# Graph network with one filter convolution and two mean-aggregation node layers

A Trainium2 kernel in raw Bass, and a series of changes to it. Each change is traced through the code, then its result is given.

The kernel runs three graph layers on five engine streams that are ordered only by semaphores; with the check's 6250 nodes of 128 features there are 49 node windows of 128 rows, in `NG` = 7 groups of `GW` = 7. In layer 0 the sync engine loads edge features and node windows, the tensor, scalar and vector engines form messages and sums, and gpsimd adds the sums by indirect DMA into eight copies in DRAM. The copies are loaded back group by group, gpsimd adds them in pairs, and identity matmuls in `wide(1)` finish the sum. Layers 1 and 2 gather rows through gpsimd, add them into `aggT` on the `ordered` way, and pass through a node phase whose results the sync engine stores. `two_ways` picks `ordered` or `general` by a flag; the check's inputs take `ordered`, since `general` could not end: in layer 2 `store(2, 0)` waits for `out_done0`, which needs all seven groups, before `load_copies(2, 3)` is issued.

## The inputs

The reference program's inputs, by name, type and shape:

~~~text
x: float32 [6250, 128]
src: int32 [106250]
dst: int32 [106250]
edge_attr_20: float32 [106250, 20]
edge_weight: float32 [106250]
L0_gnn_W_in: float32 [128, 128]
L0_gnn_b_in: float32 [128]
L0_gnn_Wf1: float32 [20, 128]
L0_gnn_bf1: float32 [128]
L0_gnn_Wf2: float32 [128, 128]
L0_gnn_bf2: float32 [128]
L0_gnn_Wo1: float32 [128, 128]
L0_gnn_bo1: float32 [128]
L0_gnn_Wo2: float32 [128, 128]
L0_gnn_bo2: float32 [128]
L1_gnn_Wl1: float32 [128, 128]
L1_gnn_bl1: float32 [128]
L1_gnn_Wr1: float32 [128, 128]
L1_gnn_Wl2: float32 [128, 128]
L1_gnn_bl2: float32 [128]
L1_gnn_Wr2: float32 [128, 128]
~~~

## The kernel

This version passes the check below. Parts that the changes do not touch are left out, as marked.

~~~python
from contextlib import ExitStack
import numpy as np
import concourse.bass as bass
from concourse import mybir
F32 = mybir.dt.float32
BF16 = mybir.dt.bfloat16
I32 = mybir.dt.int32
ALU = mybir.AluOpType
ACT = mybir.ActivationFunctionType
AX = mybir.AxisListType
P = 128
LOG2 = float(np.log(2.0))
CAP = 20.0
EPS = 1e-5
def gnn_program(nc, x, src, dst, edge_attr, edge_weight, W_in, b_in, Wf1, bf1, Wf2, bf2, Wo1, bo1,
                Wo2, bo2, Wl1, bl1, Wr1, Wl2, bl2, Wr2, out):
    N, F = x.shape
    E, K = edge_attr.shape
    assert F == P
    T = -(-E // P)
    U = 8
    Q = -(-T // (4 * U)) * U
    NI = Q // U
    TP = 4 * Q
    NW = -(-N // P)
    GW = 7
    NG = NW // GW
    NP = NW * P
    AW = NP + P
    SL = -(-T // P)
    TC = SL * P
    FULLT = E // P
    REST = E - FULLT * P
    FULLQ = E // (4 * P)
    RESTQ = E - FULLQ * 4 * P
    C = 4
    assert NW == NG * GW and N % P and SL == GW and TC >= TP and REST and FULLQ == Q - 1 and C == 4
    def internal(name, shape, dt=F32):
        return nc.dram_tensor(name, shape, dt, kind="Internal").ap()
# ... lines 40 to 44 left out
    with ExitStack() as ctx:
        def sb(name, shape, dt=F32):
            return ctx.enter_context(nc.sbuf_tensor(name, shape, dt))
        def sem(name):
            return ctx.enter_context(nc.semaphore(name))
# ... lines 50 to 81 left out
        NB = 5
# ... lines 83 to 106 left out
        yv = sb("yv", [P, 2, GW, F])
        stats = sb("stats", [P, NW, 6])
        mv = sb("mv", [P, NW, 2])
        rs = sb("rs", [P, 4, NW])
        rcnt = sb("rcnt", [P, 2, NW])
        flat = ring[:, :, :, :].rearrange("p u j f -> p (u j f)")
        yT = rows[:, :, :, :].rearrange("p u j f -> p (u j f)")[:, 0:GW * F].rearrange("p (w f) -> p w f", f=F)
        gT = sums[:, :, :, :].rearrange("p b j f -> p (b j f)")[:, 0:GW * F]
        nS = act_buf[:, :, :].rearrange("p b c -> p (b c)")[:, 0:2 * GW * F].rearrange("p (b c) -> p b c", b=2)
        def copies(l):
            return [v[:, 0:C * GW * F].rearrange("p (k w f) -> p k w f", k=C, f=F) for v in (flat, aggT, root)[:2 if l else 3]]
        nT = aggT[:, 4 * GW * F:5 * GW * F]
        def te(v):
            return v.rearrange("p (s e) -> p s e", e=P)
        dst_i, src_i, ew_te, dst_te, src_te, rel_te, diff = (root[:, k * TC:(k + 1) * TC] for k in range(7))
        dst_i, src_i = dst_i.bitcast(I32), src_i.bitcast(I32)
        valid, edge_no = (nS[:, k, :] for k in range(2))
        viol = yv[:, 0].rearrange("p w f -> p (w f)")
        rel_bf = yv[:, 1].rearrange("p w f -> p (w f)")[:, 0:TC // 2].bitcast(BF16)
        xT = flat[:, 0:GW * P]
        h_sb = aggT
        bias3 = flat[0:3, 1024:1024 + NB * F].rearrange("r (n f) -> r n f", f=F)
        bres = [flat[0:3, 1664 + k * NB * F:1664 + (k + 1) * NB * F].rearrange("r (n f) -> r n f", f=F) for k in range(2)]
        bpart = [flat[0:3, 2944 + k * 320:2944 + (k + 1) * 320].bitcast(BF16).rearrange("r (n f) -> r n f", f=F) for k in range(3)]
        ps = ctx.enter_context(nc.psum_tensor("ps", [P, 8, 512], F32))
        def wide(k):
            return ps[:, 2 * k:2 * k + 2, :].rearrange("p b c -> p (b c)")
        def windows(v):
            return v.rearrange("p (w f) -> p w f", f=F)
        s = {n: sem(n) for n in """te_loads w_loads x_pad pads consts chainp chainv chaina zeroed zero_stored
# ... lines 137 to 139 left out
            z2_ready spread_ready rows_psum rows_sb x_ready same_ready other_ready add_idx_ready
            sums_ready sums_sb adds_begun quads_begun loads_begun idx_staged spare_ready
            hist_ready hist_used cnt_ready hot_ready1 hot_ready2 agg_ready1 agg_ready2 acc_done1 acc_done2
            agg_clear1 agg_clear2""".split()}
        x_loaded = [sem(f"x_loaded{g}") for g in range(NG)]
        f_loaded = [sem(f"f_loaded{u}") for u in range(U)]
        arrived = [sem(f"arrived{u}") for u in range(U)]
        windows_loaded = [sem(f"windows_loaded{u}") for u in range(U)]
        added = [[sem(f"added{b}_{j}") for j in range(C)] for b in range(2)]
        of_layers = {"stored0 stored1 copies_loaded0 copies_loaded1 copies_loaded2 pairs_summed copies_summed agg_sb": (0, 1, 2),
                     "nt_psum nt_soft ssp out_psum sum_done": (0,),
                     "var_done rstd": (0, 2),
                     "scale_done out_done0 out_done1": (2,),
                     "rows_psum row_done": (1, 2),
                     "y_done yt_psum yt_sb root_psum root_done": (0, 1)}
        node = [{n: sem(f"{n}_{l}") for ns, ls in of_layers.items() if l in ls for n in ns.split()} for l in range(3)]
        block = ctx.enter_context(nc.Block())
        STAGED = 2 * NI + 1
        def edge_steps(eng, skew, step):
            for u in range(U):
                step(0, u)
            with eng.Fori(1, NI) as i:
                for u in range(U):
                    step(i, u)
            for u in range(skew):
                step(NI, u)
        def back(i, u, k):
            d = u - k
            i, u = i + d // U, d % U
            if isinstance(i, int) and not 0 <= i < NI:
                return None
            return i, u, i * U + u
        def later(q, n):
            return not isinstance(q, int) or q >= n
        def wait_added(eng, k, v, q, base, ago, accumulators=range(C)):
            if base or later(q, 2 + 2 * ago):
                for j in accumulators:
                    eng.wait_ge(added[v % 2][j], 16 * (base // 2 + k * (U // 2) + v // 2 - ago))
        def load_firsts(eng, regs, q):
            eng.load(regs, first_row[0:1, bass.ds(4 * q, 4)])
            return [eng.snap(r, min_val=0, max_val=NP - P) for r in regs]
        def two_ways(eng, ordered, general, chain=(0,)):
            eng.wait_ge(s["flag_ready"], 1)
            way = eng.alloc_register("way")
            eng.load([way], flag[0:1, 0:1])
            with eng.If_eq(way, 1):
                before = chain[0]
                ordered()
            with eng.Else():
                if chain[0] != before:
                    chain[0] = before
                general()
        def normalise(eng, h):
            for w in range(h * GW, (h + 1) * GW):
                y = root[:, w * F:(w + 1) * F]
                ins = eng.tensor_scalar(y, y, mv[:, w, 0:1], rs[:, 2, w:w + 1], ALU.subtract, ALU.mult)
            return ins
        def all_stored(eng, n, extra=0):
            eng.wait_ge(n["stored0"], 16 * (NG - NG // 2 + extra))
            eng.wait_ge(n["stored1"], 16 * (NG // 2))
        @block.sync
        def _(sp):
# ... lines 202 to 227 left out
            load_te(ew_te, edge_weight)
            for g in range(1, NG):
                load_x(g)
            for t, d in ((wf2, Wf2), (wo1, Wo1), (wo2, Wo2), (wraw[:, 0, :], Wl1),
                         (wraw[:, 1, :], Wr1), (wraw[:, 2, :], Wl2), (wraw[:, 3, :], Wr2), (wf1[0:K, :], Wf1)):
                sp.dma_start(t[:, :], d).then_inc(s["w_loads"], 16)
            sp.dma_start(wf1[K:K + 1, :], bf1.rearrange("(a f) -> a f", a=1)).then_inc(s["w_loads"], 16)
            sp.dma_start(bo1c[:, :], bo1.rearrange("(f a) -> f a", a=1), allow_slow_non_contiguous=True).then_inc(s["w_loads"], 16)
            sp.wait_ge(s["zeroed"], 1)
            sp.wait_ge(s["te_ready"], 1)
            for a in acc_dram[0]:
                sp.dma_start(a.rearrange("(p w) f -> p (w f)", p=P), aggT[:, :]).then_inc(s["zero_stored"], 16)
            sp.dma_start(h_dram[NP:AW, :], aggT[:, 0:F]).then_inc(s["zero_stored"], 16)
            sp.wait_ge(s["rel_sb"], 1)
            sp.dma_start(rel_dram.rearrange("(s t e) -> t s e", t=P, e=P), te(rel_bf)).then_inc(s["rel_stored"], 16)
            for g in range(NG):
                sp.wait_ge(s["h_sb"], g + 1)
                sp.dma_start(h_dram[g * GW * P:(g + 1) * GW * P, :].rearrange("(w p) f -> p w f", p=P),
                             windows(h_sb[:, g * GW * F:(g + 1) * GW * F])).then_inc(s["h_stored"], 16)
            f_v = edge_attr[0:FULLQ * 4 * P, :].rearrange("(q p a) k -> p q (a k)", p=P, a=4)
            regs = [sp.alloc_register(f"sp_first{j}") for j in range(4)]
            def load_features(q, u):
                if later(q, U):
                    sp.wait_ge(s["ft_ready"], q - U + 2)
                    sp.sem_inc(s["loads_begun"], 1)
                if isinstance(q, int) and q == FULLQ - 1:
                    fp, e0 = RESTQ // 4, FULLQ * 4 * P
                    sp.dma_start(f_sb[:, u, :], f_v[:, q, :]).then_inc(s["f_rest"], 16)
                    sp.dma_start(f_sb[fp:fp + 1, u + 1, 0:(RESTQ % 4) * K],
                                 edge_attr[e0 + 4 * fp:E, :].rearrange("(p a) k -> p (a k)", p=1)).then_inc(s["f_rest"], 16)
                    sp.wait_ge(s["f_rest"], 32)
                    sp.dma_start(f_sb[0:fp, u + 1, :], edge_attr[e0:e0 + 4 * fp, :].rearrange("(p a) k -> p (a k)", a=4)).then_inc(f_loaded[u], 16)
                else:
                    sp.dma_start(f_sb[:, u:u + 2, :], f_v[:, bass.ds(q, 2), :]).then_inc(f_loaded[u], 16)
            def load_keys(q, u, keys, base=0):
                if base or later(q, 4):
# ... lines 264 to 268 left out
                sp.dma_start(dest[:, 0:n], row).then_inc(s[f"key_loaded{u // 2 % 2}"], 16)
            def sp_steps(step):
                for u in range(U):
                    step(0, u)
# ... lines 273 to 277 left out
            def ordered0(i, u):
# ... lines 279 to 284 left out
                    row = rel_dram[bass.ds(q * 4 * P, 8 * P)].rearrange("(a e) -> a e", a=1).broadcast_to([P, 8 * P])
                    sp.dma_start(rel_row[:, u % 4:u % 4 + 2, :].rearrange("p a e -> p (a e)"), row
                                 ).then_inc(s[f"rel_loaded{u // 2 % 2}"], 16)
                    load_keys(q, u, src)
                firsts = load_firsts(sp, regs, q)
                if later(q, U):
                    sp.wait_ge(s["rows_psum"], q - U + 1)
                sp.sem_inc(s["loads_begun"], 1)
                for j in range(4):
                    sp.dma_start(ring[:, u, j, :], h_dram[bass.ds(firsts[j], P), :]).then_inc(windows_loaded[u], 16)
            def general_edges(l):
                def step(i, u):
                    q = i * U + u
                    if u % 2 == 0:
                        if l == 0:
                            load_features(q, u)
                        load_keys(q, u, dst if l else src, l * Q)
                sp_steps(step)
            def store(l, h):
                n = node[l]
                w0 = h * GW
                if l == 2:
                    sp.wait_ge(n[f"out_done{h % 2}"], h // 2 + 1)
                else:
                    sp.wait_ge(n["y_done"], h + 1)
                rows_out = (x_sb[:, :, :], windows(root[:, :]), windows(root[:, :]))[l]
                if l < 2:
                    target = (x1_dram, h1_dram)[l]
                    sp.dma_start(target[w0 * P:(w0 + GW) * P, :].rearrange("(w p) f -> p w f", p=P),
                                 rows_out[:, w0:w0 + GW, :]).then_inc(n[f"stored{h % 2}"], 16)
                else:
                    full = min(GW, NW - 1 - w0)
                    sp.dma_start(out[w0 * P:(w0 + full) * P, :].rearrange("(w p) f -> p w f", p=P),
                                 rows_out[:, w0:w0 + full, :]).then_inc(n[f"stored{h % 2}"], 16)
                    if full < GW:
                        sp.dma_start(out[(NW - 1) * P:N, :], rows_out[0:N - (NW - 1) * P, w0 + full, :]).then_inc(n[f"stored{h % 2}"], 16)
            def load_copies(l, g):
                n = node[l]
                for b in range(2):
                    t, places = 2 * g + b, copies(l)
                    if t >= len(places):
                        sp.wait_ge(n["copies_summed"], t - len(places) + 1)
                    for k in range(C):
                        sp.dma_start(places[t % len(places)][:, k], acc_dram[l][C * b + k][g * GW * P:(g + 1) * GW * P, :]
                                     .rearrange("(w p) f -> p w f", p=P)).then_inc(n[f"copies_loaded{t % len(places)}"], 16)
            def node_traffic(l, summed):
                n = node[l]
                if summed:
                    for a in added[0] + added[1]:
                        sp.wait_ge(a, 16 * Q // 2 * (l + 1))
                    load_copies(l, 0)
                for g in range(NG + 1):
                    if summed and g + 1 < NG:
                        load_copies(l, g + 1)
                    if g:
                        store(l, g - 1)
            def ordered():
                sp.wait_ge(s["h_stored"], 16 * NG)
                sp.wait_ge(s["zero_stored"], 16 * (2 * C + 1))
                sp.wait_ge(s["rel_stored"], 16)
                sp.wait_ge(s["first_ready"], 1)
                sp_steps(ordered0)
                node_traffic(0, True)
                node_traffic(1, False)
                node_traffic(2, False)
            def general():
                sp.wait_ge(s["zeroed"], 2)
                for a in acc_dram[1] + acc_dram[2]:
                    sp.dma_start(a.rearrange("(p w) f -> p (w f)", p=P), aggT[:, :]).then_inc(s["zero_stored"], 16)
                general_edges(0)
                node_traffic(0, True)
                general_edges(1)
                node_traffic(1, True)
                general_edges(2)
                node_traffic(2, True)
            two_ways(sp, ordered, general)
            all_stored(sp, node[2], 1)
        @block.gpsimd
        def _(pool):
            def const(ins):
                ins.then_inc(s["chainp"], 1)
                const.n += 1
                pool.wait_ge(s["chainp"], const.n)
            const.n = 0
            const(nc.gpsimd.memset(prev_i[:, :], 0))
            nc.gpsimd.memset(root[:, 0:3 * TC].bitcast(I32), 0).then_inc(s["pads"], 1)
            const(nc.gpsimd.memset(ident[:, :], 0.0))
            const(nc.gpsimd.affine_select(out=ident[:, :], in_=ident[:, :], compare_op=ALU.not_equal, fill=1.0,
# ... lines 373 to 382 left out
            def gather(table, i, u, ring_free, staged0):
                q = i * U + u
                if u % 4 == 0:
                    pool.wait_ge(s["idx_staged"], staged0 + 2 * i + u // 4 + 1)
                if later(q, U):
                    pool.wait_ge(ring_free[0], ring_free[1] + q - U + 1)
                pool.sem_inc(s["quads_begun"], 1)
                for j in range(4):
                    nc.gpsimd.indirect_dma_start(
                        out=ring[:, u, j, :], out_offset=None, in_=table[:, :],
                        in_offset=bass.IndirectOffsetOnAxis(ap=idx_stage[:, u // 4, 4 * (u % 4) + j:4 * (u % 4) + j + 1], axis=0),
                    ).then_inc(arrived[u], 16)
            def add(l, k, v, q, base):
                pool.wait_ge(s["add_idx_ready"], base + q + 1)
                pool.wait_ge(s["sums_sb"], base + q + 1)
                for j in range(C):
                    wait_added(pool, k, v, q, base, 0, [j])
                    pool.sem_inc(s["adds_begun"], 1)
                    nc.gpsimd.indirect_dma_start(
                        out=acc_dram[l][C * (v % 2) + j][:, :],
                        out_offset=bass.IndirectOffsetOnAxis(ap=add_idx[:, v % 4, j:j + 1], axis=0),
                        in_=sums[:, v % 4, j, :], in_offset=None, compute_op=ALU.add,
                    ).then_inc(added[v % 2][j], 16)
            def sum_pairs(l):
                n, places = node[l], copies(l)
                for t in range(2 * NG):
                    c = places[t % len(places)]
                    pool.wait_ge(n[f"copies_loaded{t % len(places)}"], 16 * C * (t // len(places) + 1))
                    nc.gpsimd.tensor_tensor(c[:, 0:2], c[:, 0:2], c[:, 2:4], ALU.add).then_inc(n["pairs_summed"], 1)
            def normalise_odd_groups():
                n = node[2]
                pool.wait_ge(n["scale_done"], 1)
                for h in range(1, NG, 2):
                    normalise(nc.gpsimd, h).then_inc(n["out_done1"], 1)
            def ordered():
                pool.wait_ge(s["zero_stored"], 16 * (2 * C + 1))
                edge_steps(pool, 0, lambda i, u: add(0, i, u, i * U + u, 0))
                sum_pairs(0)
                for l, table in ((1, x1_dram), (2, h1_dram)):
                    all_stored(pool, node[l - 1])
                    edge_steps(pool, 0, lambda i, u: gather(table, i, u, (s[f"agg_ready{l}"], 0), STAGED * (l - 1)))
                normalise_odd_groups()
            def general():
                pool.wait_ge(s["zero_stored"], 16 * (6 * C + 1))
                pool.wait_ge(s["h_stored"], 16 * NG)
                for l, table in enumerate((h_dram, x1_dram, h1_dram)):
                    if l:
                        all_stored(pool, node[l - 1])
                    def step(i, u):
                        if back(i, u, 0):
                            gather(table, i, u, (s["sums_ready"], l * Q), STAGED * l)
                        c = back(i, u, 3)
                        if c:
                            add(l, *c, l * Q)
                    edge_steps(pool, 3, step)
                    sum_pairs(l)
                normalise_odd_groups()
            two_ways(pool, ordered, general)
        @block.scalar
        def _(act):
            chain = [0]
            def link(ins):
                chain[0] += 1
                ins.then_inc(s["chaina"], 1)
                act.wait_ge(s["chaina"], chain[0])
            for g in range(NG + 1):
                if g < NG:
                    act.wait_ge(s["xt_psum"], g + 1)
                    if g >= 1:
                        act.wait_ge(s["h_psum"], g)
                    nc.scalar.copy(xT, wide(g % 2)[:, 0:GW * P]).then_inc(s["xt_sb"], 1)
                if g >= 1:
                    act.wait_ge(s["h_psum"], g)
                    if g == 1:
                        act.wait_ge(s["zero_stored"], 16 * (2 * C + 1))
                    if g == 1:
                        act.wait_ge(s["zeroed"], 1)
                    nc.scalar.copy(h_sb[:, (g - 1) * GW * F:g * GW * F], wide(2 + (g - 1) % 2)[:, 0:GW * F]).then_inc(s["h_sb"], 1)
            for n, t in enumerate((src_idx, dst_idx, weight, slot)):
                act.wait_ge(s["te_psum"], n + 1)
                nc.scalar.copy(t[:, :], wide(n % 2)[:, 0:TC]).then_inc(s["te_sb"], 1)
            act.wait_ge(s["first_psum"], 1)
            nc.scalar.copy(first_row[:, :], wide(2)[0:1, 0:TC]).then_inc(s["first_ready"], 1)
            def stage(table, i, half, round0, seen0):
                if seen0 or later(i, 1):
                    for u in range(4 * half, 4 * half + 4):
                        act.wait_ge(arrived[u], 64 * (round0 + i))
                nc.scalar.copy(idx_stage[:, half, :], table[:, bass.ds(i * 32 + 16 * half, 16)]).then_inc(s["idx_staged"], 1)
            def stage_steps(table, round0, seen0):
                def step(i, u):
                    if u == 4:
                        stage(table, i + 1, 0, round0, seen0)
                    if u == 0 and later(i, 1):
                        stage(table, i, 1, round0, seen0)
                return step
# ... lines 478 to 498 left out
            def keep_sums(k, v, q, base):
                act.wait_ge(s["sums_ready"], base + q + 1)
                wait_added(act, k, v, q, base, 1)
                nc.scalar.copy(sums[:, v % 4], ps[:, 5 + v % 2, :].rearrange("p (j f) -> p j f", f=F)).then_inc(s["sums_sb"], 1)
            def ordered0(i, u):
                c = back(i, u, 5)
# ... lines 505 to 508 left out
                if c:
                    _, v, q = c
                    act.wait_ge(s["rows_psum"], q + 1)
                    if later(q, 4):
                        act.wait_ge(s["sums_ready"], q - 3)
                    nc.scalar.copy(rows[:, v % 4], ps[:, 7, :].rearrange("p (j f) -> p j f", f=F)).then_inc(s["rows_sb"], 1)
            def general_step(l):
                stages = stage_steps(src_idx if l else dst_idx, NI * l, l > 0)
                def step(i, u):
                    c = back(i, u, 4)
                    if c:
                        keep_sums(*c, l * Q)
                    if l == 0:
                        radial(i, u)
                    if back(i, u, 0):
                        stages(i, u)
                return step
            def node_phase(l, summed):
                n = node[l]
                for g in range(NG + 1):
                    if summed and g < NG:
                        act.wait_ge(n["copies_summed"], 2 * (g + 1))
                        if g >= 1:
                            act.wait_ge(n["nt_psum" if l == 0 else "rows_psum"], g)
                        nc.scalar.copy(gT, wide(1)[:, 0:GW * F]).then_inc(n["agg_sb"], 1)
                    if l == 0 and g < NG:
                        act.wait_ge(n["nt_psum"], g + 1)
                        if g >= 1:
                            act.wait_ge(n["ssp"], g)
                        v = wide(2)[:, 0:GW * F]
                        link(nc.scalar.activation(nT, v, ACT.Relu, bias=cap_bo1[:, :], scale=-1.0))
                        link(nc.scalar.activation(nT, nT, ACT.Exp, bias=cap_col[:, :], scale=-1.0))
                        nc.scalar.activation(nT, nT, ACT.Ln, bias=half_col[:, :], scale=0.5).then_inc(n["nt_soft"], 1)
                    h = g - 1
                    if l == 0 and h >= 0:
                        inverse_deviation(n, h, GW)
                if l == 2:
                    inverse_deviation(n, NG - 1, NW)
# ... lines 547 to 549 left out
                nc.scalar.activation(rs[:, 1, 0:c], rs[:, 0, 0:c], ACT.Exp, scale=-0.5).then_inc(n["rstd"], 1)
            def roots(l):
                n = node[l]
                for h in range(NG):
                    act.wait_ge(n["yt_psum"], h + 1)
                    if h >= 1:
                        act.wait_ge(n["root_psum"], h)
                    nc.scalar.copy(yT.rearrange("p w f -> p (w f)"), wide(1)[:, 0:GW * F]).then_inc(n["yt_sb"], 1)
                    act.wait_ge(n["root_psum"], h + 1)
                    if l == 1 and h == 0:
                        all_stored(act, n)
                    nc.scalar.copy(root[:, h * GW * F:(h + 1) * GW * F], wide(3)[:, 0:GW * F]).then_inc(n["root_done"], 1)
            def ordered():
                act.wait_ge(s["te_sb"], 4)
                edge_steps(act, 5, ordered0)
                stage(src_idx, 0, 0, 0, False)
                stage(src_idx, 0, 1, 0, False)
                node_phase(0, True)
                roots(0)
                edge_steps(act, 0, stage_steps(src_idx, 0, False))
                next_first(1)
                node_phase(1, False)
                roots(1)
                edge_steps(act, 0, stage_steps(src_idx, NI, True))
                node_phase(2, False)
            def next_first(rounds):
                for half in range(2):
                    for u in range(4 * half, 4 * half + 4):
                        act.wait_ge(arrived[u], 64 * NI * rounds)
                    act.wait_ge(s["idx_staged"], STAGED * rounds + half)
                    nc.scalar.copy(idx_stage[:, half, :], src_idx[:, 16 * half:16 * half + 16]).then_inc(s["idx_staged"], 1)
            def general():
                act.wait_ge(s["te_sb"], 4)
                stage(dst_idx, 0, 0, 0, False)
                stage(dst_idx, 0, 1, 0, False)
                edge_steps(act, 4, general_step(0))
                next_first(1)
                node_phase(0, True)
                roots(0)
                edge_steps(act, 4, general_step(1))
                next_first(2)
                node_phase(1, True)
                roots(1)
                edge_steps(act, 4, general_step(2))
                node_phase(2, True)
            two_ways(act, ordered, general, chain)
        @block.vector
        def _(dve):
            chain = [0]
            def then_chain(ins):
                chain[0] += 1
                ins.then_inc(s["chainv"], 1)
            def link(ins):
                then_chain(ins)
                dve.wait_ge(s["chainv"], chain[0])
            nc.vector.memset(x_sb[:, NW - 1, :], 0.0).then_inc(s["x_pad"], 1)
            nc.vector.memset(aggT[:, :], 0.0).then_inc(s["zeroed"], 1)
            for t, value in ((cap_col[:, :], CAP), (half_col[:, :], 0.5), (eps_col[:, :], EPS), (ones3[:, :], 1.0), (fT[:, :, :], 1.0)):
                then_chain(nc.vector.memset(t, value))
# ... lines 609 to 622 left out
            then_chain(nc.vector.tensor_scalar(cap_bo1[:, :], bo1c[:, :], -1.0, CAP, ALU.mult, ALU.add))
            nc.vector.tensor_scalar(bo1_log2[:, :], bo1c[:, :], -LOG2, None, ALU.add).then_inc(s["bias_ready"], 1)
            dve.wait_ge(s["te_loads"], 16 * (9 + SL))
            then_chain(nc.vector.tensor_scalar(valid, edge_no, float(E), None, ALU.is_lt))
# ... lines 627 to 647 left out
            def end_with_minus_one(t):
                link(nc.vector.tensor_scalar(t[:, FULLT:FULLT + 1], t[:, FULLT:FULLT + 1], tail_col[:, 0:1], tail_col[:, 1:2], ALU.mult, ALU.add))
                link(nc.vector.memset(t[:, FULLT + 1:TC], -1.0))
            def make_spare(col):
                link(nc.vector.tensor_scalar(spare[:, :], col[:, :], -1.0, tail_col[:, 2:3], ALU.mult, ALU.add))
# ... lines 653 to 658 left out
            def late_tables():
                dve.wait_ge(s["te_sb"], 4)
                hi = dst_hi[:, :].bitcast(I32)
                lo = dst_lo[:, :].bitcast(I32)
                link(nc.vector.tensor_copy(dst_col[:, :], dst_idx[:, :]))
                link(nc.vector.tensor_scalar(hi, dst_idx[:, :], 7, None, ALU.arith_shift_right))
                link(nc.vector.tensor_scalar(lo, dst_idx[:, :], P - 1, None, ALU.bitwise_and))
                link(nc.vector.tensor_copy(dst_hi[:, :], hi))
                link(nc.vector.tensor_copy(dst_lo[:, :], lo))
                end_with_minus_one(dst_lo)
                end_with_minus_one(dst_col)
                end_with_minus_one(slot)
# ... lines 671 to 733 left out
            def ordered12(l):
                hot_ready, agg_ready, acc_done = s[f"hot_ready{l}"], s[f"agg_ready{l}"], s[f"acc_done{l}"]
                def step(i, u):
                    c = back(i, u, 0)
                    if c:
                        _, v, q = c
                        if later(q, 2):
                            dve.wait_ge(agg_ready, q - 1)
                        for j in range(4):
                            ins = nc.vector.tensor_scalar(hot[:, v % 2, j, :], iota_row[:, :], slot[:, bass.ds(4 * q + j, 1)],
                                                          None, ALU.is_equal)
                        ins.then_inc(hot_ready, 1)
                        if l == 1:
                            histogram(v, q, dst_lo, dst_hi)
                    c = back(i, u, 1)
                    if c:
                        _, v, q = c
                        firsts = load_firsts(dve, dve_regs, q)
                        dve.wait_ge(agg_ready, q + 1)
                        for j in range(4):
                            if j or later(q, 1):
                                dve.wait_ge(acc_done, 4 * q + j)
                            a = aggT[:, bass.ds(firsts[j], P)]
                            nc.vector.tensor_tensor(a, ps[:, 5 + v % 2, j * P:(j + 1) * P], a, ALU.add).then_inc(acc_done, 1)
                edge_steps(dve, 1, step)
            def moments(yw, w0):
# ... lines 760 to 771 left out
            def node_phase0():
                n = node[0]
                for g in range(NG + 1):
                    if g < NG:
                        dve.wait_ge(n["nt_soft"], g + 1)
                        if g >= 2:
                            dve.wait_ge(n["out_psum"], g - 1)
                        nc.vector.scalar_tensor_tensor(nS[:, g % 2, :], wide(2)[:, 0:GW * F], bo1_log2[:, :], nT,
                                                       ALU.add, ALU.max).then_inc(n["ssp"], 1)
                    h = g - 1
                    if h >= 0:
                        xw, yw = x_sb[:, h * GW:(h + 1) * GW, :], yv[:, h % 2]
                        dve.wait_ge(n["out_psum"], h + 1)
                        nc.vector.tensor_tensor(yw, windows(wide(0)[:, 0:GW * F]), xw, ALU.add).then_inc(n["sum_done"], 1)
                        dve.wait_ge(n["sum_done"], h + 1)
                        moments(yw, 0).then_inc(n["var_done"], 1)
                        dve.wait_ge(n["rstd"], h + 1)
                        link(newton(GW))
                        for j in range(GW):
                            ins = nc.vector.tensor_scalar(xw[:, j, :], yw[:, j, :], mv[:, j, 0:1], rs[:, 2, j:j + 1],
                                                          ALU.subtract, ALU.mult)
                        ins.then_inc(n["y_done"], 1)
                        dve.wait_ge(n["y_done"], h + 1)
            def node_phase(l):
                n = node[l]
                for h in range(NG):
                    yw = windows(root[:, h * GW * F:(h + 1) * GW * F])
                    dve.wait_ge(n["rows_psum"], h + 1)
                    for j in range(GW):
                        w = h * GW + j
                        ins = nc.vector.scalar_tensor_tensor(yw[:, j, :], wide(2 * (h % 2))[:, j * F:(j + 1) * F], rcnt[:, 1, w:w + 1],
                                                             yw[:, j, :], ALU.mult, ALU.add)
                    ins.then_inc(n["row_done"], 1)
                    dve.wait_ge(n["row_done"], h + 1)
                    if l == 1:
                        nc.vector.tensor_scalar(yw, yw, 0.0, None, ALU.max).then_inc(n["y_done"], 1)
                    else:
                        link(nc.vector.scalar_tensor_tensor(yw, yw, 0.0, x_sb[:, h * GW:(h + 1) * GW, :], ALU.max, ALU.add))
                        moments(yw, h * GW).then_inc(n["var_done"], 1)
                if l == 2:
                    dve.wait_ge(n["rstd"], 1)
                    newton(NW).then_inc(n["scale_done"], 1)
                    dve.wait_ge(n["scale_done"], 1)
                    for h in range(0, NG, 2):
                        normalise(nc.vector, h).then_inc(n["out_done0"], 1)
            def clear_agg(l):
                dve.wait_ge(node[l]["rows_psum" if l else "copies_summed"], NG if l else 2 * NG)
                if l == 0:
                    dve.wait_ge(node[0]["ssp"], NG)
                nc.vector.memset(aggT[:, :], 0.0).then_inc(s[f"agg_clear{l + 1}"], 1)
                dve.wait_ge(s[f"agg_clear{l + 1}"], 1)
            def ordered():
                late_tables()
                edge_steps(dve, 3, ordered0)
                node_phase0()
                clear_agg(0)
                ordered12(1)
                counts()
                node_phase(1)
                clear_agg(1)
                ordered12(2)
                node_phase(2)
            def general():
                dve.wait_ge(s["h_stored"], 16 * NG)
                nc.vector.memset(aggT[:, :], 0.0).then_inc(s["zeroed"], 1)
                late_tables()
                general_edges(0)
                node_phase0()
                make_spare(dst_col)
                general_edges(1)
                counts()
                node_phase(1)
                general_edges(2)
                node_phase(2)
            def general_edges(l):
                def step(i, u):
                    if l == 0:
                        ssp(i, u)
                    c = back(i, u, 2)
                    if c:
                        k, v, q = c
                        equal_keys(k, v, q, dst_col if l else src_col, l * Q)
                        if l == 1:
                            histogram(v, q, dst_lo, dst_hi)
                        if l == 0:
                            dve.wait_ge(arrived[v], 64 * (k + 1))
                            messages(v, q, ring[:, v])
                edge_steps(dve, 2, step)
            two_ways(dve, ordered, general, chain)
        @block.tensor
        def _(pe):
# ... lines 863 to 871 left out
            for g in range(NG):
                pe.wait_ge(x_loaded[g], 16 if g < NG - 1 else 32)
                if g >= 2:
                    pe.wait_ge(s["xt_sb"], g - 1)
# ... lines 876 to 881 left out
                if g >= 2:
                    pe.wait_ge(s["h_sb"], g - 1)
                hp = wide(2 + g % 2)
                bias(hp[:, 0:GW * F], 0)
# ... lines 886 to 888 left out
                ins.then_inc(s["h_psum"], 1)
            pe.wait_ge(s["h_sb"], NG)
            pe.wait_ge(s["te_ready"], 1)
            nc.tensor.matmul(ps[:, 6, 0:2], ones[:, :], flag_f[:, 0:2], start=True, stop=True).then_inc(s["flag_psum"], 1)
            for n, v in enumerate((src_te, dst_te, ew_te, rel_te)):
                if n >= 2:
# ... lines 895 to 945 left out
            def ordered0(i, u):
                radial(i, u)
                c = back(i, u, 2)
                if c:
                    k, v, q = c
                    pe.wait_ge(s["spread_ready"], q + 1)
                    pe.wait_ge(windows_loaded[v], 64 * (k + 1))
                    if later(q, 1):
                        pe.wait_ge(s["rows_sb"], q)
# ... lines 955 to 969 left out
            def ordered12(l):
                hot_ready, agg_ready, acc_done = s[f"hot_ready{l}"], s[f"agg_ready{l}"], s[f"acc_done{l}"]
                def step(i, u):
                    q = i * U + u
                    pe.wait_ge(hot_ready, q + 1)
                    if later(q, 2):
                        pe.wait_ge(acc_done, 4 * (q - 1))
                    pe.wait_ge(arrived[u], 64 * (NI * (l - 1) + i + 1))
                    for j in range(4):
                        ins = nc.tensor.matmul(ps[:, 5 + u % 2, j * P:(j + 1) * P], ring[:, u, j, :], hot[:, u % 2, j, :],
                                               start=True, stop=True)
                    ins.then_inc(agg_ready, 1)
                    if l == 1:
                        count(u, q)
                edge_steps(pe, 0, step)
                pe.wait_ge(acc_done, TP)
            def general_edges(l):
                def step(i, u):
                    if l == 0:
                        radial(i, u)
                    c = back(i, u, 3)
                    if c:
                        k, v, q = c
                        if l == 0:
                            pe.wait_ge(s["x_ready"], q + 1)
                        else:
                            pe.wait_ge(arrived[v], 64 * (NI * l + k + 1))
                        if l == 1:
                            count(v, q)
                        sum_keys(v, q, l * Q, ring[:, v])
                edge_steps(pe, 3, step)
            def node_phase(l, summed):
                n = node[l]
                for g in range(NG + 1):
                    if summed and g < NG:
                        if g >= 1:
                            pe.wait_ge(n["agg_sb"], g)
                        for b in range(2):
                            t, places = 2 * g + b, copies(l)
                            pe.wait_ge(n["pairs_summed"], t + 1)
                            for j in range(GW):
                                for k in range(2):
                                    ins = nc.tensor.matmul(wide(1)[:, j * P:(j + 1) * P], places[t % len(places)][:, k, j, :], ident[:, :],
                                                           start=b == 0 and k == 0 and j % 4 == 0, stop=b == 1 and k == 1,
                                                           skip_group_check=True)
                            ins.then_inc(n["copies_summed"], 1)
                        pe.wait_ge(n["agg_sb"], g + 1)
                    if l == 0 and g < NG:
                        if g >= 1:
                            pe.wait_ge(n["ssp"], g)
                        nc.tensor.matmul(wide(2)[:, 0:512], wo1[:, :], gT[:, 0:512], start=True, stop=True)
                        nc.tensor.matmul(wide(2)[:, 512:GW * F], wo1[:, :], gT[:, 512:GW * F], start=True, stop=True).then_inc(n["nt_psum"], 1)
                    if l and g < NG:
                        if g >= 2:
# ... lines 1024 to 1031 left out
                    if l == 0 and 0 <= h < NG:
# ... lines 1033 to 1039 left out
                        ins.then_inc(n["out_psum"], 1)
            def roots(l, summed):
                n = node[l]
                if summed:
                    pe.wait_ge(n["agg_sb"], NG)
                for h in range(NG):
                    pe.wait_ge(n["y_done"], h + 1)
# ... lines 1047 to 1064 left out
            def ordered():
                edge_steps(pe, 4, ordered0)
                node_phase(0, True)
                roots(0, True)
                ordered12(1)
                node_phase(1, False)
                roots(1, False)
                ordered12(2)
                node_phase(2, False)
            def general():
                for l in range(3):
                    general_edges(l)
                    node_phase(l, True)
                    if l < 2:
                        roots(l, True)
            two_ways(pe, ordered, general)
_INS = ["x", "src", "dst", "edge_attr_20", "edge_weight"] + [f"L0_gnn_{n}" for n in (
    "W_in", "b_in", "Wf1", "bf1", "Wf2", "bf2", "Wo1", "bo1", "Wo2", "bo2")] + [
    f"L1_gnn_{n}" for n in ("Wl1", "bl1", "Wr1", "Wl2", "bl2", "Wr2")]
def kernel(**inputs):
# ... lines 1085 to 1088 left out
    for name in _INS:
        a = np.ascontiguousarray(inputs[name])
        arrays[f"in_{name}"] = a
        args.append(nc.dram_tensor(f"in_{name}", a.shape, mybir.dt.from_np(a.dtype), kind="ExternalInput").ap())
    shape = inputs["x"].shape
    args.append(nc.dram_tensor("out_0", shape, F32, kind="ExternalOutput").ap())
# ... lines 1095 to 1098 left out
~~~

## The check

Each version is built for the chip and then run in the instruction-level simulator with its race detector on. The run must end, and the outputs must be finite and agree with the reference within bounds. A version can fail by a data race (a PSUM bank conflict among them), a semaphore race, a deadlock, NaN or inf, wrong values, a read of memory that it has not written, or a refusal by the build. The simulator fills memory that was never written with NaN and refuses most reads of bytes that still belong to an earlier tile.

## Change 1, to the kernel above

This one passes the check and is taken as given; a later change starts from it.

~~~diff
--- before.py
+++ after.py
@@ -124,7 +124,10 @@
         viol = yv[:, 0].rearrange("p w f -> p (w f)")
         rel_bf = yv[:, 1].rearrange("p w f -> p (w f)")[:, 0:TC // 2].bitcast(BF16)
         xT = flat[:, 0:GW * P]
-        h_sb = aggT
+        h_places = [v[:, k * GW * F:(k + 1) * GW * F] for v in (
+            rows[:, :, :, :].rearrange("p u j f -> p (u j f)"), hot[:, :, :, :].rearrange("p u j f -> p (u j f)"),
+            sums[:, :, :, :].rearrange("p b j f -> p (b j f)"), key_row[:, :, :].rearrange("p u e -> p (u e)").bitcast(F32))
+            for k in range(2)][0:NG]
         bias3 = flat[0:3, 1024:1024 + NB * F].rearrange("r (n f) -> r n f", f=F)
         bres = [flat[0:3, 1664 + k * NB * F:1664 + (k + 1) * NB * F].rearrange("r (n f) -> r n f", f=F) for k in range(2)]
         bpart = [flat[0:3, 2944 + k * 320:2944 + (k + 1) * 320].bitcast(BF16).rearrange("r (n f) -> r n f", f=F) for k in range(3)]
@@ -234,7 +237,6 @@
             sp.dma_start(wf1[K:K + 1, :], bf1.rearrange("(a f) -> a f", a=1)).then_inc(s["w_loads"], 16)
             sp.dma_start(bo1c[:, :], bo1.rearrange("(f a) -> f a", a=1), allow_slow_non_contiguous=True).then_inc(s["w_loads"], 16)
             sp.wait_ge(s["zeroed"], 1)
-            sp.wait_ge(s["te_ready"], 1)
             for a in acc_dram[0]:
                 sp.dma_start(a.rearrange("(p w) f -> p (w f)", p=P), aggT[:, :]).then_inc(s["zero_stored"], 16)
             sp.dma_start(h_dram[NP:AW, :], aggT[:, 0:F]).then_inc(s["zero_stored"], 16)
@@ -243,7 +245,7 @@
             for g in range(NG):
                 sp.wait_ge(s["h_sb"], g + 1)
                 sp.dma_start(h_dram[g * GW * P:(g + 1) * GW * P, :].rearrange("(w p) f -> p w f", p=P),
-                             windows(h_sb[:, g * GW * F:(g + 1) * GW * F])).then_inc(s["h_stored"], 16)
+                             windows(h_places[g])).then_inc(s["h_stored"], 16)
             f_v = edge_attr[0:FULLQ * 4 * P, :].rearrange("(q p a) k -> p q (a k)", p=P, a=4)
             regs = [sp.alloc_register(f"sp_first{j}") for j in range(4)]
             def load_features(q, u):
@@ -328,16 +330,16 @@
                         sp.dma_start(places[t % len(places)][:, k], acc_dram[l][C * b + k][g * GW * P:(g + 1) * GW * P, :]
                                      .rearrange("(w p) f -> p w f", p=P)).then_inc(n[f"copies_loaded{t % len(places)}"], 16)
             def node_traffic(l, summed):
-                n = node[l]
                 if summed:
                     for a in added[0] + added[1]:
                         sp.wait_ge(a, 16 * Q // 2 * (l + 1))
                     load_copies(l, 0)
-                for g in range(NG + 1):
-                    if summed and g + 1 < NG:
-                        load_copies(l, g + 1)
-                    if g:
-                        store(l, g - 1)
+                lead = NG if l == 2 else 1
+                for g in range(1, NG + lead):
+                    if summed and g < NG:
+                        load_copies(l, g)
+                    if g >= lead:
+                        store(l, g - lead)
             def ordered():
                 sp.wait_ge(s["h_stored"], 16 * NG)
                 sp.wait_ge(s["zero_stored"], 16 * (2 * C + 1))
@@ -348,7 +350,6 @@
                 node_traffic(1, False)
                 node_traffic(2, False)
             def general():
-                sp.wait_ge(s["zeroed"], 2)
                 for a in acc_dram[1] + acc_dram[2]:
                     sp.dma_start(a.rearrange("(p w) f -> p (w f)", p=P), aggT[:, :]).then_inc(s["zero_stored"], 16)
                 general_edges(0)
@@ -453,11 +454,7 @@
                     nc.scalar.copy(xT, wide(g % 2)[:, 0:GW * P]).then_inc(s["xt_sb"], 1)
                 if g >= 1:
                     act.wait_ge(s["h_psum"], g)
-                    if g == 1:
-                        act.wait_ge(s["zero_stored"], 16 * (2 * C + 1))
-                    if g == 1:
-                        act.wait_ge(s["zeroed"], 1)
-                    nc.scalar.copy(h_sb[:, (g - 1) * GW * F:g * GW * F], wide(2 + (g - 1) % 2)[:, 0:GW * F]).then_inc(s["h_sb"], 1)
+                    nc.scalar.copy(h_places[g - 1], wide(2 + (g - 1) % 2)[:, 0:GW * F]).then_inc(s["h_sb"], 1)
             for n, t in enumerate((src_idx, dst_idx, weight, slot)):
                 act.wait_ge(s["te_psum"], n + 1)
                 nc.scalar.copy(t[:, :], wide(n % 2)[:, 0:TC]).then_inc(s["te_sb"], 1)
@@ -832,8 +829,6 @@
                 ordered12(2)
                 node_phase(2)
             def general():
-                dve.wait_ge(s["h_stored"], 16 * NG)
-                nc.vector.memset(aggT[:, :], 0.0).then_inc(s["zeroed"], 1)
                 late_tables()
                 general_edges(0)
                 node_phase0()
~~~

## Change 2, to the kernel above

~~~diff
--- before.py
+++ after.py
@@ -113,8 +113,7 @@
         yT = rows[:, :, :, :].rearrange("p u j f -> p (u j f)")[:, 0:GW * F].rearrange("p (w f) -> p w f", f=F)
         gT = sums[:, :, :, :].rearrange("p b j f -> p (b j f)")[:, 0:GW * F]
         nS = act_buf[:, :, :].rearrange("p b c -> p (b c)")[:, 0:2 * GW * F].rearrange("p (b c) -> p b c", b=2)
-        def copies(l):
-            return [v[:, 0:C * GW * F].rearrange("p (k w f) -> p k w f", k=C, f=F) for v in (flat, aggT, root)[:2 if l else 3]]
+        copies = [v[:, 0:C * GW * F].rearrange("p (k w f) -> p k w f", k=C, f=F) for v in (flat, aggT)]
         nT = aggT[:, 4 * GW * F:5 * GW * F]
         def te(v):
             return v.rearrange("p (s e) -> p s e", e=P)
@@ -146,7 +145,7 @@
         arrived = [sem(f"arrived{u}") for u in range(U)]
         windows_loaded = [sem(f"windows_loaded{u}") for u in range(U)]
         added = [[sem(f"added{b}_{j}") for j in range(C)] for b in range(2)]
-        of_layers = {"stored0 stored1 copies_loaded0 copies_loaded1 copies_loaded2 pairs_summed copies_summed agg_sb": (0, 1, 2),
+        of_layers = {"stored0 stored1 copies_loaded0 copies_loaded1 copies_summed agg_sb": (0, 1, 2),
                      "nt_psum nt_soft ssp out_psum sum_done": (0,),
                      "var_done rstd": (0, 2),
                      "scale_done out_done0 out_done1": (2,),
@@ -234,7 +233,6 @@
             sp.dma_start(wf1[K:K + 1, :], bf1.rearrange("(a f) -> a f", a=1)).then_inc(s["w_loads"], 16)
             sp.dma_start(bo1c[:, :], bo1.rearrange("(f a) -> f a", a=1), allow_slow_non_contiguous=True).then_inc(s["w_loads"], 16)
             sp.wait_ge(s["zeroed"], 1)
-            sp.wait_ge(s["te_ready"], 1)
             for a in acc_dram[0]:
                 sp.dma_start(a.rearrange("(p w) f -> p (w f)", p=P), aggT[:, :]).then_inc(s["zero_stored"], 16)
             sp.dma_start(h_dram[NP:AW, :], aggT[:, 0:F]).then_inc(s["zero_stored"], 16)
@@ -321,12 +319,11 @@
             def load_copies(l, g):
                 n = node[l]
                 for b in range(2):
-                    t, places = 2 * g + b, copies(l)
-                    if t >= len(places):
-                        sp.wait_ge(n["copies_summed"], t - len(places) + 1)
+                    if g:
+                        sp.wait_ge(n["copies_summed"], 2 * g - 1 + b)
                     for k in range(C):
-                        sp.dma_start(places[t % len(places)][:, k], acc_dram[l][C * b + k][g * GW * P:(g + 1) * GW * P, :]
-                                     .rearrange("(w p) f -> p w f", p=P)).then_inc(n[f"copies_loaded{t % len(places)}"], 16)
+                        sp.dma_start(copies[b][:, k], acc_dram[l][C * b + k][g * GW * P:(g + 1) * GW * P, :]
+                                     .rearrange("(w p) f -> p w f", p=P)).then_inc(n[f"copies_loaded{b}"], 16)
             def node_traffic(l, summed):
                 n = node[l]
                 if summed:
@@ -403,12 +400,6 @@
                         out_offset=bass.IndirectOffsetOnAxis(ap=add_idx[:, v % 4, j:j + 1], axis=0),
                         in_=sums[:, v % 4, j, :], in_offset=None, compute_op=ALU.add,
                     ).then_inc(added[v % 2][j], 16)
-            def sum_pairs(l):
-                n, places = node[l], copies(l)
-                for t in range(2 * NG):
-                    c = places[t % len(places)]
-                    pool.wait_ge(n[f"copies_loaded{t % len(places)}"], 16 * C * (t // len(places) + 1))
-                    nc.gpsimd.tensor_tensor(c[:, 0:2], c[:, 0:2], c[:, 2:4], ALU.add).then_inc(n["pairs_summed"], 1)
             def normalise_odd_groups():
                 n = node[2]
                 pool.wait_ge(n["scale_done"], 1)
@@ -417,7 +408,6 @@
             def ordered():
                 pool.wait_ge(s["zero_stored"], 16 * (2 * C + 1))
                 edge_steps(pool, 0, lambda i, u: add(0, i, u, i * U + u, 0))
-                sum_pairs(0)
                 for l, table in ((1, x1_dram), (2, h1_dram)):
                     all_stored(pool, node[l - 1])
                     edge_steps(pool, 0, lambda i, u: gather(table, i, u, (s[f"agg_ready{l}"], 0), STAGED * (l - 1)))
@@ -435,7 +425,6 @@
                         if c:
                             add(l, *c, l * Q)
                     edge_steps(pool, 3, step)
-                    sum_pairs(l)
                 normalise_odd_groups()
             two_ways(pool, ordered, general)
         @block.scalar
@@ -1005,12 +994,11 @@
                         if g >= 1:
                             pe.wait_ge(n["agg_sb"], g)
                         for b in range(2):
-                            t, places = 2 * g + b, copies(l)
-                            pe.wait_ge(n["pairs_summed"], t + 1)
+                            pe.wait_ge(n[f"copies_loaded{b}"], 16 * C * (g + 1))
                             for j in range(GW):
-                                for k in range(2):
-                                    ins = nc.tensor.matmul(wide(1)[:, j * P:(j + 1) * P], places[t % len(places)][:, k, j, :], ident[:, :],
-                                                           start=b == 0 and k == 0 and j % 4 == 0, stop=b == 1 and k == 1,
+                                for k in range(C):
+                                    ins = nc.tensor.matmul(wide(1)[:, j * P:(j + 1) * P], copies[b][:, k, j, :], ident[:, :],
+                                                           start=b == 0 and k == 0 and j % 4 == 0, stop=b == 1 and k == C - 1,
                                                            skip_group_check=True)
                             ins.then_inc(n["copies_summed"], 1)
                         pe.wait_ge(n["agg_sb"], g + 1)
~~~

The change removes `sum_pairs`, lets the tensor engine add all four copies by identity matmuls, keeps two copy buffers for every layer, and drops a `te_ready` wait. Two things are to be checked: whether the `copies_summed` and `copies_loaded` thresholds keep each load and its matmuls apart in `copies[b]`, and whether the `start` flags make `wide(1)` accumulate all eight copies exactly once.

Each `load_copies(l, g)` issues four DMAs into `copies[b]`, adding 4 × 16 = 64 to `copies_loaded{b}`, and the tensor engine waits for the full `16 * C * (g + 1)`. The last matmul of a set raises `copies_summed`; set b of group g - 1 is number 2g - 1 + b, the value that the next load into `copies[b]` awaits. The Trainium skill's page "TensorE: Matmul & The Clock Gate" says that matmuls complete in program order, so no load overtakes a read, and no later DMA can fill an earlier count. `nT` starts at column 3584 of `aggT`, where `copies[1]` ends.

`wide(1)` is banks 2 and 3. `start` is set only at b = 0, k = 0 and j = 0 or 4, the first matmul in each bank. By the Trainium skill's page "PSUM — Partial Sum Buffer" it clears the bits of the whole bank, so every slice is overwritten by its first matmul and then takes seven more: 2 × 4 = 8 copies, once each. The next group's matmuls wait for `agg_sb`.

The tensor engine waits for `te_ready` itself, and the DMAs right behind the dropped wait read only `aggT`, which `zeroed` orders. Without `sum_pairs`, gpsimd's gathers into `ring` still wait for `all_stored`, whose stores need `y_done` for all groups and so every matmul that reads `flat`.

Verdict: it passes the check.

Result: the version passed the check.

## Change 3, on top of change 1

~~~diff
--- before.py
+++ after.py
@@ -159,9 +159,11 @@
         block = ctx.enter_context(nc.Block())
         STAGED = 2 * NI + 1
         def edge_steps(eng, skew, step):
-            for u in range(U):
-                step(0, u)
-            with eng.Fori(1, NI) as i:
+            peeled = 1
+            for i in range(peeled):
+                for u in range(U):
+                    step(i, u)
+            with eng.Fori(peeled, NI) as i:
                 for u in range(U):
                     step(i, u)
             for u in range(skew):
@@ -334,12 +336,11 @@
                     for a in added[0] + added[1]:
                         sp.wait_ge(a, 16 * Q // 2 * (l + 1))
                     load_copies(l, 0)
-                lead = NG if l == 2 else 1
-                for g in range(1, NG + lead):
-                    if summed and g < NG:
-                        load_copies(l, g)
-                    if g >= lead:
-                        store(l, g - lead)
+                for g in range(NG + 1):
+                    if summed and g + 1 < NG:
+                        load_copies(l, g + 1)
+                    if g:
+                        store(l, g - 1)
             def ordered():
                 sp.wait_ge(s["h_stored"], 16 * NG)
                 sp.wait_ge(s["zero_stored"], 16 * (2 * C + 1))
~~~

The change writes the first iteration of `edge_steps` through a `peeled` constant of one and gives `node_traffic` a single loop that loads group `g + 1` before storing group `g - 1` in all layers. Two things are to be checked: whether no `out_done` wait in `store` on an executed way needs a `load_copies` issued after it, and whether `edge_steps` still covers each iteration exactly once.

`ordered` calls `node_traffic(2, False)`. With `summed` False the loop issues no `load_copies`, only `store(2, 0)` to `store(2, 6)`, so no `out_done` wait has a load behind it. `general` would stop at `store(2, 0)`, ahead of `load_copies(2, 3)`, exactly as the kernel above would; the check's inputs take `ordered`.

Layer 0 is the one summed layer there, and its stores wait for `y_done`. The vector engine raises `y_done` to h + 1 in trip h + 1, behind `nt_soft` at h + 2 for h below 6, which needs the copies of group h + 1. By `store(0, h)` every load up to group h + 2, or the last one, is issued. `load_copies(0, g + 1)` fills sets 2g + 2 and 2g + 3 of three places and waits for `copies_summed` at 2g and 2g + 1, sets of groups g - 1 and g, whose loads stand earlier. The printed waits on `stored0` and `stored1` come after `sum_pairs(0)` or later.

`peeled` is 1, so `edge_steps` emits `step(0, u)` for eight u, then `Fori` from 1 to `NI`: each iteration once.

Verdict: it passes the check.

Result: the version passed the check.

## Change 4, to the kernel above

~~~diff
--- before.py
+++ after.py
@@ -234,7 +234,6 @@
             sp.dma_start(wf1[K:K + 1, :], bf1.rearrange("(a f) -> a f", a=1)).then_inc(s["w_loads"], 16)
             sp.dma_start(bo1c[:, :], bo1.rearrange("(f a) -> f a", a=1), allow_slow_non_contiguous=True).then_inc(s["w_loads"], 16)
             sp.wait_ge(s["zeroed"], 1)
-            sp.wait_ge(s["te_ready"], 1)
             for a in acc_dram[0]:
                 sp.dma_start(a.rearrange("(p w) f -> p (w f)", p=P), aggT[:, :]).then_inc(s["zero_stored"], 16)
             sp.dma_start(h_dram[NP:AW, :], aggT[:, 0:F]).then_inc(s["zero_stored"], 16)
~~~

The change removes the sync engine's wait on `te_ready` ahead of the DMAs that write zeros from `aggT` to `acc_dram[0]` and the tail of `h_dram`. Two things are to be checked: whether `zeroed` and `zero_stored` alone keep `aggT` zero and unwritten while those DMAs read it, and whether no later access relied on `te_ready` being ordered through the sync engine or `zero_stored`.

The vector engine's memset of `aggT` raises `zeroed` to 1, and the sync engine still waits for that. Eight DMAs into `acc_dram[0]` and one into `h_dram[NP:AW, :]` follow, adding 9 × 16 = 144 to `zero_stored`. `h_sb` is `aggT`, and the scalar engine's first copy into it, at `g == 1`, waits for `16 * (2 * C + 1)`, also 144. All nine reads have therefore ended before the zeros are overwritten.

The views `src_te`, `dst_te`, `ew_te` and `rel_te` lie in `root`, and the tensor engine has its own `pe.wait_ge(s["te_ready"], 1)` ahead of the loop over them. The scalar engine's four copies wait for `te_psum` and raise `te_sb`, and both ways begin there with `act.wait_ge(s["te_sb"], 4)`. The sync engine's load into `root`, set t = 2 of `load_copies(0, 1)`, comes after the full `added` counts. Each `add` waits for `sums_sb`, which `keep_sums` raises behind `te_sb` at 4. The order thus runs through the tensor engine, and the store of `rel_bf` waits for `rel_sb` itself.

Verdict: it passes the check.

Result: the version passed the check.

## Change 5, on top of change 2

~~~diff
--- before.py
+++ after.py
@@ -545,8 +545,8 @@
                         act.wait_ge(n["root_psum"], h)
                     nc.scalar.copy(yT.rearrange("p w f -> p (w f)"), wide(1)[:, 0:GW * F]).then_inc(n["yt_sb"], 1)
                     act.wait_ge(n["root_psum"], h + 1)
-                    if l == 1 and h == 0:
-                        all_stored(act, n)
+                    if l == 1:
+                        act.wait_ge(n[f"stored{h % 2}"], 16 * (h // 2 + 1))
                     nc.scalar.copy(root[:, h * GW * F:(h + 1) * GW * F], wide(3)[:, 0:GW * F]).then_inc(n["root_done"], 1)
             def ordered():
                 act.wait_ge(s["te_sb"], 4)
~~~

The change replaces the scalar engine's single `all_stored` wait in `roots(1)` with a wait per group on `stored0` or `stored1` before that group of `root` is overwritten. Two things are to be checked: whether `16 * (h // 2 + 1)` on a semaphore shared by several store DMAs proves that group `h`'s store has finished, and whether `root_psum` proves that all engine reads of that group have ended.

In layer 1 each `store(l, h)` is one DMA that reads group h of `root` and adds 16 to `stored0` or `stored1`; groups 0, 2, 4 and 6 share `stored0`. Between them the sync engine waits only for `y_done` at h + 1. The tensor engine enters `roots(1, False)` after all seven groups of `node_phase(1, False)`, so stores of later groups can be in flight when the scalar engine reaches h = 0.

There it waits for `stored0` at `16 * (h // 2 + 1)` = 16. A 128-partition DMA runs on 16 engines, each adding 1 when its own share lands, as the Trainium skill's page "DMA: Bandwidth & Descriptors" states. Twelve increments of group 0 and four of group 2 make 16 as well. The count does not name group 0's store, so the copy into `root[:, 0:896]` may overwrite rows that this DMA still reads, on a chip too.

`root_psum` is a tensor engine count. It follows that engine's `y_done` wait for the group, but it says nothing about a DMA and cannot supply the missing order.

Verdict: it fails with a semaphore race.

Result: the version failed with a semaphore race.

~~~text
SemaphoreRace: Activation (I-5320) waits for semaphore $221 stored0_1 >= 16, which can be met by SP (I-1175) (incremented it to 16) and also by SP (I-1187) (incremented it to 64): on hardware the wait may pass after either.
~~~
